# A change to a kernel

A Trainium2 kernel in raw Bass. Each change is traced through the code before it is run; then its result is given, and at the end why.

## The inputs

From the reference program:

~~~python
kernel_name = 'mk_hybrid_d1_jaxref_r4_a3fcd7'
~~~

The reference program's inputs, by name, type and shape:

~~~text
L0_attn_a_hidden_states: float32 [8, 512, 256]
L0_attn_a_Wq: float32 [256, 256]
L0_attn_a_bq: float32 [256]
L0_attn_a_Wk: float32 [256, 256]
L0_attn_a_bk: float32 [256]
L0_attn_a_Wv: float32 [256, 256]
L0_attn_a_bv: float32 [256]
L0_attn_a_Wo: float32 [256, 256]
L0_attn_a_bo: float32 [256]
L0_attn_b_conv_w: float32 [256, 1, 4]
L0_attn_b_conv_b: float32 [256]
L0_attn_b_x_proj_dt_w: float32 [64, 256]
L0_attn_b_dt_proj_w: float32 [256, 64]
L0_attn_b_dt_proj_b: float32 [256]
L0_attn_b_B_proj_w: float32 [16, 256]
L0_attn_b_C_proj_w: float32 [16, 256]
L0_attn_b_A_log: float32 [256, 16]
L0_attn_b_D_param: float32 [256]
L0_ffn_router_w: float32 [256, 8]
L0_ffn_w1: float32 [8, 256, 512]
L0_ffn_w3: float32 [8, 256, 512]
L0_ffn_w2: float32 [8, 512, 256]
~~~

## The kernel

This version passes the check below. Parts that the changes do not touch are left out, as marked.

~~~python
from contextlib import ExitStack
import concourse.bass as bass
from concourse import mybir
F32 = mybir.dt.float32
BF16 = mybir.dt.bfloat16
I32 = mybir.dt.int32
ALU = mybir.AluOpType
ACT = mybir.ActivationFunctionType
AX = mybir.AxisListType
P = 128
B, S, H = 8, 512, 256
NH, HD = 16, 16
T = B * S
NT = T // P
QT = S // P
HC = H // P
E, F = 8, 512
# ... lines 18 to 25 stand in the diff
MTILES = ROUTED // P + E - 1
MTILES += MTILES % 2
SPARE = MTILES - ROUTED // P
ROWS = E * CAP + SPARE * P
LB = 4
RB = 8
NS, RANK, TAPS = 16, 64, 4
BCR = 2 * NS
MASKED = -1e30
BIG = 3.0e38
LN_EXP = 'natural_log_exp_and_others'
MAGIC = 12582912.0
CF_ID, CF_TRI, CF_ONE = 0, P, 2 * P
CF_IOTA = 3 * P
CF_FRESH = CF_IOTA + QT * E
CF_REGION = CF_FRESH + QT * E
CF_PART = CF_REGION + E
CF_TB = CF_PART + 1
CF_N = CF_TB + MTILES * E
CB_ID, CB_MT, CB_MR, CB_SEL = 0, 128, 256, 384
CB_N = CB_SEL + BCR * P
def rows(v, n):
    return v.rearrange("(a n) -> a n", a=1).to_broadcast([P, n])
def build_attention(nc, sems, x, cf, cb, d, eps, way, rest, x_rest):
    ident = cf[:, CF_ID:CF_ID + P]
    ident_b = cb[:, CB_ID:CB_ID + P]
    mask_t = cb[:, CB_MT:CB_MT + P]
    mask_r = cb[:, CB_MR:CB_MR + P]
    KOFF = [0, 512, 896, 1152]
    PTW = 1280
    HG = 32
    with ExitStack() as ctx:
        def sb(name, shape, dt=F32):
            return ctx.enter_context(nc.sbuf_tensor(name, shape, dt))
        def ps(name, shape):
            return ctx.enter_context(nc.psum_tensor(name, shape, F32))
        used = []
        def sem(name):
            used.append(sems.enter_context(nc.semaphore(name)))
            return used[-1]
        wqkvo = sb("wqkvo", [P, 4, HC, H])
        qkbias = sb("qkbias", [P, 4])
        vbias = sb("vbias", [P, H])
        obias = sb("obias", [P, H])
        stats = sb("at_stats", [P, QT, 6])
        mv = sb("at_mv", [P, QT, 2])
        lnvar = sb("at_lnvar", [P, QT])
        rstd = sb("at_rstd", [P, QT])
        pause = sb("at_pause", [P, 1])
        xh = sb("at_xh", [P, QT, H])
        xT = sb("at_xT", [P, HC, S])
        qk32 = sb("qk32", [P, 4, S])
        parts = sb("parts", [P, SPLITS, 4, S], BF16)
        KS = [sb(f"KS{i}", [MROWS, NH, S], BF16) for i in range(2)]
        QS = [sb(f"QS{i}", [MROWS, NH, S], BF16) for i in range(2)]
        V = [sb(f"V{i}", [P, QT, NH, HG]) for i in range(2)]
        rowmax = sb("rowmax", [P, QT, NH])
        m32 = sb("m32", [NH, S])
        mparts = sb("mparts", [NH, SPLITS, S], BF16)
        probs = [sb(f"probs{i}", [P, PTW]) for i in range(4)]
        recip = sb("recip", [P, 2, QT, 4])
        oT = sb("oT", [P, S])
        attn = sb("attn", [P, QT, H])
        attnT = sb("attnT", [P, HC, S])
        scr = nc.dram_tensor("qk_parts", [2, SPLITS, 4, P, S], BF16).ap()
        sc = [ps(f"sc{i}", [P, 512]) for i in range(3)]
        mx = [ps(f"mx{i}", [P, 512]) for i in range(2)]
        O = ps("O", [P, 512])
        misc = [ps(f"misc{i}", [P, 512]) for i in range(2)]
        w_in = sem("w_in")
        ones_set = sem("ones_set")
        stat_done = sem("stat_done")
        var_ready = sem("var_ready")
        ln_done = sem("ln_done")
        rstd_ready = sem("rstd_ready")
        xh_ready = sem("xh_ready")
        xT_psum = sem("xT_psum")
        xT_ready = sem("xT_ready")
        qk_psum = sem("qk_psum")
        qk_evac = sem("qk_evac")
        qk_rest1 = sem("qk_rest1")
# ... lines 107 to 113 stand in the diff
        mx_read = sem("mx_read")
        mT_psum = sem("mT_psum")
        mT_evac = sem("mT_evac")
        m_rest1 = sem("m_rest1")
        m_part2 = sem("m_part2")
        m_part3 = sem("m_part3")
        m_stacked = sem("m_stacked")
        sc_psum = sem("sc_psum")
        exp_done = sem("exp_done")
        pv_done = sem("pv_done")
        oT_evac = sem("oT_evac")
        o_turned = sem("o_turned")
        recip_done = sem("recip_done")
        o_read = sem("o_read")
        aT_psum = sem("aT_psum")
        aT_evac = sem("aT_evac")
        wo_psum = sem("wo_psum")
        wo_sum = sem("wo_sum")
        wo_evac = sem("wo_evac")
        NW = 7
        way.begin(sems, ctx, [misc[1], misc[0]], misc[0], attnT)
        def schedule(eng, norm, project, values, maxima, attend):
            for b in range(2):
                norm(b)
                project(b, b)
                values(b, b)
            maxima(0, 0)
            attend(0, 0, True, True)
            with eng.Fori(0, (B - 4) // 2) as it:
                for par in range(2):
                    attend(2 * it + 1 + par, 1 - par, True, True)
            attend(B - 3, 1, True, True)
            attend(B - 2, 0, True, False)
            attend(B - 1, 1, False, False)
# ... lines 148 to 153 stand in the diff
            if slot < FIRST_SLOT:
                return range(0)
            a = (slot - FIRST_SLOT) * PER_SLOT
            return range(a, min(a + PER_SLOT, len(units)))
        block = ctx.enter_context(nc.Block())
        @block.sync
        def _(sp):
            for i, w in enumerate(("Wq", "Wk", "Wv", "Wo")):
                sp.dma_start(wqkvo[:, i], d[w].rearrange("(c p) n -> p c n", p=P)).then_inc(w_in, 16)
            sp.dma_start(qkbias[:, :], d["bqk"]).then_inc(w_in, 16)
            sp.dma_start(vbias[:, :], rows(d["bv"], H)).then_inc(w_in, 16)
            sp.dma_start(obias[:, :], rows(d["bo"], H)).then_inc(w_in, 16)
# ... lines 166 to 187 stand in the diff
                    sp.dma_start(QS[par][KROWS + s:KROWS + s + 1], mparts[:, s, :]).then_inc(m_stacked, 16)
            def norm(b):
                pass
            def project(b, par):
                store_parts(b, par)
                stack(b, par)
            def values(b, par):
                pass
            def attend(b, par, nxt, more):
                if nxt:
                    maxima(b + 1, 1 - par)
                if more:
                    store_parts(b + 2, par)
                    stack(b + 2, par)
            schedule(sp, norm, project, values, maxima, attend)
        @block.gpsimd
        def _(pool):
            def norm(b):
                pass
            def project(b, par):
                pass
            def values(b, par):
                pass
            def maxima(b, par):
                pool.wait_ge(mT_evac, b + 1)
                nc.gpsimd.tensor_tensor(m32[:, :], m32[:, :], mparts[:, 0, :], ALU.subtract).then_inc(m_rest1, 1)
                pool.wait_ge(m_part2, b + 1)
                nc.gpsimd.tensor_tensor(mparts[:, 2, :], m32[:, :], mparts[:, 1, :], ALU.subtract).then_inc(m_part3, 1)
            def attend(b, par, nxt, more):
                if not isinstance(b, int) or b >= 1:
                    way.scatter(pool, b - 1, 1 - par)
                if nxt:
                    maxima(b + 1, 1 - par)
            way.start_pool(pool)
            schedule(pool, norm, project, values, maxima, attend)
            way.scatter(pool, B - 1, (B - 1) % 2)
        @block.scalar
        def _(act):
            def norm(b):
                act.wait_ge(var_ready, b + 1)
                nc.scalar.activation(lnvar[:, :], mv[:, :, 1], ACT.Ln, bias=eps[:, 0:1]).then_inc(ln_done, 1)
                act.wait_ge(ln_done, b + 1)
                nc.scalar.activation(rstd[:, :], lnvar[:, :], ACT.Exp, scale=-0.5).then_inc(rstd_ready, 1)
            def turned(b):
                for c in range(HC):
                    act.wait_ge(xT_psum, HC * b + c + 1)
                    nc.scalar.copy(xT[:, c, :], misc[1 - c][:, :]).then_inc(xT_ready, 1)
            def queries_keys(b, js):
                if not isinstance(b, int) or b >= 1:
                    act.wait_ge(qk_part3, b)
                    act.wait_ge(parts_out, 16 * b)
                for j in js:
                    act.wait_ge(qk_psum, 4 * b + j + 1)
                    nc.scalar.activation(parts[:, 0, j, :], misc[1 - j % 2][:, :], ACT.Identity, bias=qkbias[:, j:j + 1])
                    nc.scalar.activation(qk32[:, j, :], misc[1 - j % 2][:, :], ACT.Identity, bias=qkbias[:, j:j + 1]).then_inc(qk_evac, 1)
            def project(b, par):
                turned(b)
                queries_keys(b, range(4))
            def values(b, par):
                pass
            def first_part(b):
                act.wait_ge(mT_psum, b + 1)
                if not isinstance(b, int) or b >= 1:
                    act.wait_ge(m_stacked, 16 * SPLITS * b)
                nc.scalar.mul(mparts[:, 0, :], misc[0][0:NH, :], -1.0)
                nc.scalar.mul(m32[:, :], misc[0][0:NH, :], -1.0).then_inc(mT_evac, 1)
            def second_part(b):
                act.wait_ge(m_rest1, b + 1)
                nc.scalar.copy(mparts[:, 1, :], m32[:, :]).then_inc(m_part2, 1)
            def maxima(b, par):
                first_part(b)
                second_part(b)
            def group_out(b, g):
                act.wait_ge(pv_done, NH * b + 4 * g + 4)
                if g or not isinstance(b, int) or b >= 1:
                    act.wait_ge(o_turned, NH // 4 * b + g)
                nc.scalar.copy(oT[:, :], O[:, :]).then_inc(oT_evac, 1)
            def attend(b, par, nxt, more):
                for h in range(NH):
                    if h >= 4 or not isinstance(b, int) or b >= 1:
                        act.wait_ge(pv_done, NH * b + h - 3)
                    for n, (c0, c1) in enumerate(((0, 512), (512, 896), (896, 1280))):
                        act.wait_ge(sc_psum, 3 * (NH * b + h) + n + 1)
                        nc.scalar.activation(probs[h % 4][:, c0:c1], sc[n][:, 0:c1 - c0], ACT.Exp,
                                             scale=HD ** -0.5).then_inc(exp_done, 1)
# ... lines 273 to 287 left out
                    if nxt and h == MAXIMA_SLOT:
                        first_part(b + 1)
                    if nxt and h == MAXIMA_SLOT + 1:
                        second_part(b + 1)
                group_out(b, NH // 4 - 1)
# ... lines 293 to 301 left out
        def _(dve):
# ... lines 303 to 321 left out
            def values(b, par):
                if not isinstance(b, int) or b >= 2:
                    dve.wait_ge(pv_done, NH * (b - 1))
                for n in range(2):
                    dve.wait_ge(v_psum, 2 * b + n + 1)
                    nc.vector.tensor_tensor(
                        V[par][:, 2 * n:2 * n + 2, :, 0:HD],
                        misc[1 - n][:, :].rearrange("p (i h e) -> p i h e", i=2, h=NH),
                        vbias[:, :].rearrange("p (a h e) -> p a h e", a=1, h=NH).to_broadcast([P, 2, NH, HD]),
                        ALU.add).then_inc(v_evac, 1)
            def unit(b, u):
                h, n, i = units[u]
                dve.wait_ge(mx_psum, len(units) * b + u + 1)
                nc.vector.tensor_reduce(rowmax[:, i, h:h + n], mx[u % 2][:, 0:n * (i + 1) * P].rearrange("p (h k) -> p h k", h=n),
                                        AX.X, ALU.max).then_inc(mx_read, 1)
            def split(b, step):
# ... lines 338 to 349 left out
            def project(b, par):
                for step in range(3):
                    split(b, step)
            def maxima(b, par):
                for u in range(len(units)):
                    unit(b, u)
            def group(b, g):
                o = misc[g % 2][:, :].rearrange("p (i h e) -> p i h e", i=QT, h=4)
                dve.wait_ge(o_turned, NH // 4 * b + g + 1)
                if g == 0 and (not isinstance(b, int) or b >= 1):
                    dve.wait_ge(aT_psum, HC * b)
                nc.vector.reciprocal(recip[:, g % 2], o[:, :, :, HD]).then_inc(recip_done, 1)
                dve.wait_ge(recip_done, NH // 4 * b + g + 1)
                a = attn[:, :, 64 * g:64 * g + 64].rearrange("p i (h e) -> p i h e", h=4)
                nc.vector.tensor_tensor(a, o[:, :, :, 0:HD],
                                        recip[:, g % 2].rearrange("p i (h a) -> p i h a", a=1).to_broadcast([P, QT, 4, HD]),
                                        ALU.mult).then_inc(o_read, 1)
            def attend(b, par, nxt, more):
                for h in range(NH):
                    if nxt:
# ... lines 370 to 375 left out
                    if more and h in SPLIT_SLOTS:
                        split(b + 2, SPLIT_SLOTS.index(h))
# ... lines 378 to 388 left out
                group(b, NH // 4 - 1)
                for n in range(2):
# ... lines 391 to 395 left out
                    nc.vector.tensor_tensor(
                        xb, xb, obias[:, :].rearrange("p (a e) -> p a e", a=1).to_broadcast([P, 2, H]),
                        ALU.add).then_inc(wo_sum, 1)
                if more:
                    values(b + 2, par)
            for i in range(2):
                nc.vector.memset(KS[i][KROWS:MROWS], 1.0).then_inc(ones_set, 1)
                nc.vector.memset(V[i][:, :, :, HD:HG], 0.0).then_inc(ones_set, 1)
                dve.wait_ge(ones_set, 3 * i + 2)
                nc.vector.memset(V[i][:, :, :, HD:HD + 1], 1.0).then_inc(ones_set, 1)
            dve.wait_ge(w_in, 16 * NW)
            way.start_dve(dve)
            schedule(dve, norm, project, values, maxima, attend)
            dve.wait_ge(wo_sum, 2 * B)
            way.stats(dve, B - 1)
            way.normalize(dve, B - 1, (B - 1) % 2)
            way.choose(dve, B - 1)
            way.place(dve, B - 1, (B - 1) % 2)
        @block.tensor
        def _(pe):
            def turn_tokens(b):
                pe.wait_ge(xh_ready, b + 1)
                if isinstance(b, int) and b < 2:
                    if b:
                        pe.wait_ge(v_evac, 2 * b)
                else:
                    pe.wait_ge(o_read, NH // 4 * (b - 2) + 2)
                for c in range(HC):
                    for i in range(QT):
                        last = nc.tensor.transpose(misc[1 - c][:, i * P:(i + 1) * P], xh[:, i, c * P:(c + 1) * P], ident)
                    last.then_inc(xT_psum, 1)
            def queries_keys(b, js):
                for j in js:
                    if j < 2:
                        pe.wait_ge(xT_ready, HC * b + 2)
                    else:
                        pe.wait_ge(qk_evac, 4 * b + j - 1)
                    for c in range(HC):
                        last = nc.tensor.matmul(misc[1 - j % 2][:, :], wqkvo[:, j // 2, c, (j % 2) * P:(j % 2 + 1) * P],
                                                xT[:, c, :], start=c == 0, stop=c == HC - 1)
                    last.then_inc(qk_psum, 1)
            def norm(b):
                pass
            def project(b, par):
                turn_tokens(b)
                queries_keys(b, range(4))
            def values(b, par):
                for n in range(2):
                    if isinstance(b, int) and b < 2:
                        pe.wait_ge(qk_evac, 4 * b + n + 3)
                    else:
                        pe.wait_ge(wo_evac, 2 * (b - 2) + n + 1)
                    for i in range(2):
                        for c in range(HC):
                            t = 2 * n + i
                            last = nc.tensor.matmul(misc[1 - n][:, i * H:(i + 1) * H], xT[:, c, t * P:(t + 1) * P],
                                                    wqkvo[:, 2, c, :], start=c == 0, stop=c == HC - 1)
                    last.then_inc(v_psum, 1)
            def unit(b, par, u):
                h0, n, i = units[u]
                if u >= 2 or not isinstance(b, int) or b >= 1:
                    pe.wait_ge(mx_read, len(units) * b + u - 1)
                w = (i + 1) * P
                for j in range(n):
                    nc.tensor.matmul(mx[u % 2][:, j * w:(j + 1) * w], QS[par][0:KROWS, h0 + j, i * P:w], KS[par][0:KROWS, h0 + j, 0:w],
                                     start=True, stop=False)
                    last = nc.tensor.matmul(mx[u % 2][:, j * w + i * P:(j + 1) * w], ident_b, mask_r, start=False, stop=True)
                last.then_inc(mx_psum, 1)
            def turn_maxima(b):
                pe.wait_ge(mx_read, len(units) * (b + 1))
                if isinstance(b, int) and b == 0:
                    pe.wait_ge(v_evac, 4)
                else:
                    pe.wait_ge(o_read, NH // 4 * b - 1)
                for i in range(QT):
# ... lines 471 to 478 stand in the diff
                for n, kts in enumerate(((0,), (1,), (2, 3))):
                    if n:
                        ahead(2)
                    if h >= 1 or not isinstance(b, int) or b >= 1:
                        pe.wait_ge(exp_done, 3 * (NH * b + h - 1) + n + 1)
                    at = 0
                    for kt in kts:
                        w = S - kt * P
                        nc.tensor.matmul(sc[n][:, at:at + w], KS[par][:, h, kt * P:(kt + 1) * P], QS[par][:, h, kt * P:S],
                                         start=True, stop=False)
                        last = nc.tensor.matmul(sc[n][:, at:at + P], ident_b, mask_t, start=False, stop=True)
                        at += w
                    last.then_inc(sc_psum, 1)
            def weigh(b, par, h0):
                pe.wait_ge(exp_done, 3 * (NH * b + h0 + 2))
                if h0 % 4 == 0 and (h0 or not isinstance(b, int) or b >= 1):
                    pe.wait_ge(oT_evac, NH // 4 * b + h0 // 4)
                for kt in range(QT):
                    for h in (h0, h0 + 1):
                        r = slice(HG * (h % 4), HG * (h % 4) + HG)
                        last = nc.tensor.matmul(O[r, kt * P:S], V[par][:, kt, h, :],
                                                probs[h % 4][:, KOFF[kt]:KOFF[kt] + S - kt * P],
                                                start=kt == 0, stop=kt == QT - 1, skip_group_check=True)
                last.then_inc(pv_done, 2)
            def turn_heads(b, g, more):
                pe.wait_ge(oT_evac, NH // 4 * b + g + 1)
                if g == 0:
                    if isinstance(b, int) and b == 0:
                        pe.wait_ge(v_evac, 4)
                    else:
                        pe.wait_ge(way.placed, b)
                elif g >= 2:
                    pe.wait_ge(o_read, NH // 4 * b + g - 1)
                    if more:
                        pe.wait_ge(qk_evac, 4 * (b + 2) + 4)
                for i in range(QT):
                    last = nc.tensor.transpose(misc[g % 2][:, i * P:(i + 1) * P], oT[:, i * P:(i + 1) * P], ident)
                last.then_inc(o_turned, 1)
# ... lines 517 to 527 stand in the diff
                    ahead(2)
                    if h and h % 2 == 0:
                        weigh(b, par, h - 2)
                    ahead(8)
                    if more and h == XT_SLOT:
                        turn_tokens(b + 2)
                    if more and h == Q_SLOT:
                        queries_keys(b + 2, range(2))
                    if more and h == K_SLOT:
                        queries_keys(b + 2, range(2, 4))
                    if not isinstance(b, int) or b >= 1:
                        if h == 1:
                            if nxt:
                                pe.wait_ge(v_evac, 2 * (b + 2))
                            else:
                                pe.wait_ge(wo_evac, 2 * b)
                            way.turn(pe, b - 1, 1 - par)
                        if h == 2:
                            way.logits(pe, b - 1)
                        if h == 4:
                            way.count(pe, b - 1)
                    if h % 4 == 1 and h > 1:
                        turn_heads(b, h // 4 - 1, more)
                    if nxt and h == MAXIMA_SLOT:
                        turn_maxima(b + 1)
                weigh(b, par, NH - 2)
                turn_heads(b, NH // 4 - 1, more)
                pe.wait_ge(o_read, NH // 4 * (b + 1))
                if nxt:
                    pe.wait_ge(mT_evac, b + 2)
                for c in range(HC):
                    for i in range(QT):
                        last = nc.tensor.transpose(misc[1 - c][:, i * P:(i + 1) * P], attn[:, i, c * P:(c + 1) * P], ident)
                    last.then_inc(aT_psum, 1)
                pe.wait_ge(aT_evac, HC * (b + 1))
                for n in range(2):
                    for i in range(2):
                        for c in range(HC):
                            t = 2 * n + i
                            last = nc.tensor.matmul(misc[1 - n][:, i * H:(i + 1) * H], attnT[:, c, t * P:(t + 1) * P],
                                                    wqkvo[:, 3, c, :], start=c == 0, stop=c == HC - 1)
                    last.then_inc(wo_psum, 1)
                if more:
                    values(b + 2, par)
            pe.wait_ge(w_in, 16 * NW)
            pe.wait_ge(ones_set, 6)
            pe.wait_ge(way.router_in, 16)
            schedule(pe, norm, project, values, maxima, attend)
            pe.wait_ge(wo_evac, 2 * B)
            way.turn(pe, B - 1, (B - 1) % 2)
            way.logits(pe, B - 1)
            way.count(pe, B - 1)
    return used + way.used
def normalize_on_act(nc, act, to, x, b, mv, rstd, minus, shift, step, count):
    nc.scalar.activation(minus[:, :], rstd[:, :], ACT.Identity, scale=-1.0).then_inc(step, 1)
    act.wait_ge(step, 2 * count + 1)
    for i in range(QT):
        last = nc.scalar.activation(shift[:, i:i + 1], mv[:, i, 0:1], ACT.Identity, scale=minus[:, i:i + 1])
    last.then_inc(step, 1)
    act.wait_ge(step, 2 * count + 2)
    for i in range(QT):
        last = nc.scalar.activation(to[:, i, :], x[:, QT * b + i, :], ACT.Identity, scale=rstd[:, i:i + 1],
                                    bias=shift[:, i:i + 1])
    return last
class Router:
    CHOOSE, PLACE = 12, 9
    def __init__(self, nc, keep_sems, keep, tag, x, cf, eps, zero, xs, scattered):
        def sb(name, shape, dt=F32):
            return keep.enter_context(nc.sbuf_tensor(f"{tag}_{name}", shape, dt))
        self.tag, self.zero, self.scattered = tag, zero, scattered
        self.router = sb("router", [P, HC, E])
        self.slots = [sb(f"slots{c}", [P, NT], I32) for c in range(2)]
        self.weights = [sb(f"weights{c}", [P, NT]) for c in range(2)]
        self.tile_expert = sb("tile_expert", [P, MTILES], I32)
# ... lines 602 to 605 left out
        self.router_in, self.step_end, self.pads_ready, self.pads_in, self.gap_ready, self.ratio_ready = (
            keep_sems.enter_context(nc.semaphore(f"{tag}_{name}"))
# ... lines 608 to 615 left out
        self.part = cf[:, CF_PART:CF_PART + 1]
        self.tiles = cf[:, CF_TB:CF_TB + MTILES * E].rearrange("p (t e) -> p t e", e=E)
    def begin(self, sems, ctx, turn_banks, logit_bank, xT=None):
        nc = self.nc
        def sb(name, shape, dt=F32):
            return ctx.enter_context(nc.sbuf_tensor(f"{self.tag}_{name}", shape, dt))
        def sem(name):
            self.used.append(sems.enter_context(nc.semaphore(f"{self.tag}_{name}")))
            return self.used[-1]
        self.used = []
# ... lines 626 to 633 left out
        self.xh = [sb(f"xh{i}", [P, QT, H]) for i in range(2)]
        self.xT = sb("xT", [P, HC, S]) if xT is None else xT
# ... lines 636 to 662 left out
    def end(self, ctx):
        nc = self.nc
        def sb(name, shape, dt=F32):
            return ctx.enter_context(nc.sbuf_tensor(f"{self.tag}_{name}", shape, dt))
# ... lines 667 to 701 left out
    def choose(self, dve, r):
# ... lines 703 to 708 left out
        def over_e(a):
            return a.rearrange("p (t a) -> p t a", a=1).to_broadcast([P, QT, E])
# ... lines 711 to 725 left out
    def place(self, dve, r, par):
# ... lines 727 to 737 left out
        then(nc.vector.tensor_tensor(self.run[:, :, :], self.run[:, :, :],
                                     self.free[:, :].rearrange("p (e a) -> p e a", a=1).to_broadcast([P, E, QT]), ALU.add))
# ... lines 740 to 752 left out
    def finish_dve(self, dve):
# ... lines 754 to 760 left out
        then(nc.vector.tensor_tensor(self.padf[:, :], self.free[:, :], self.part.to_broadcast([P, E]), ALU.add))
# ... lines 762 to 767 left out
        then(nc.vector.tensor_tensor(self.tcmp[:, :, :], self.tiles,
                                     self.ends[:, :].rearrange("p (a e) -> p a e", a=1).to_broadcast([P, MTILES, E]), ALU.is_ge))
# ... lines 770 to 773 left out
        then(nc.vector.tensor_tensor(self.cmp[:, :, :, :], self.slotr[:, :, :].rearrange("p c (t a) -> p c t a", a=1).to_broadcast(shape),
                                     self.region[:, 1:E].rearrange("p (a b e) -> p a b e", a=1, b=1).to_broadcast(shape), ALU.is_ge))
        then(nc.vector.tensor_tensor(self.cmp[:, :, :, :], self.cmp[:, :, :, :],
                                     self.delta[:, 0:E - 1].rearrange("p (a b e) -> p a b e", a=1, b=1).to_broadcast(shape), ALU.mult))
# ... lines 778 to 782 left out
        then(nc.vector.tensor_tensor(self.tcmp[:, :, :], self.tcmp[:, :, :],
                                     self.delta[:, :].rearrange("p (a e) -> p a e", a=1).to_broadcast([P, MTILES, E]), ALU.mult))
# ... lines 785 to 827 left out
    def _tick(self, n):
        return self.nc.gpsimd.tensor_tensor(self.tick[:, n:n + 1], self.part, self.part, ALU.mult)
# ... lines 830 to 849 left out
def build_experts(nc, sems, tag, cf, weights, weights_in, w_in, xs, ys, tile_expert, tile_row, stored):
    ident = cf[:, CF_ID:CF_ID + P]
    w1, w3, w2 = weights
    with ExitStack() as ctx:
        def sb(name, shape, dt=F32):
            return ctx.enter_context(nc.sbuf_tensor(f"{tag}_{name}", shape, dt))
        def ps(name, shape):
            return ctx.enter_context(nc.psum_tensor(f"{tag}_{name}", shape, F32))
        def sem(name):
            return sems.enter_context(nc.semaphore(f"{tag}_{name}"))
        xin = sb("xin", [P, LB, H])
# ... lines 861 to 864 left out
        yo = sb("yo", [P, LB, H])
# ... lines 866 to 887 left out
        def _(sp):
            for e in range(1, E):
                sp.wait_ge(w_in, 48 * e)
                for w, w_dram in zip(weights, weights_in):
                    sp.dma_start(w[:, e], w_dram[e].rearrange("(c p) f -> p c f", p=P)).then_inc(w_in, 16)
        @block.gpsimd
        def _(pool):
# ... lines 895 to 909 left out
        def _(act):
# ... lines 911 to 928 left out
        def _(dve):
            def put_out(it, t, par, n):
                dve.wait_ge(out_done, t + 1)
                nc.vector.tensor_copy(yo[:, n, :], out_p[par][:, 0:H]).then_inc(y_ready, 1)
# ... lines 933 to 955 left out
        def _(pe):
# ... lines 957 to 985 left out
            def down(t, par):
# ... lines 987 to 990 left out
                for c in range(FC):
                    last = nc.tensor.matmul(out_p[par][:, 0:H], hT[par][:, c, :], w2[:, e, c, :], start=c == 0, stop=c == FC - 1)
# ... lines 993 to 1013 left out
class Gather:
    def __init__(self, nc, sems, ctx, tag, x, ys, way, fetched):
        self.nc, self.x, self.ys, self.way, self.fetched = nc, x, ys, way, fetched
        self.got = ctx.enter_context(nc.sbuf_tensor(f"{tag}_got", [P, RB, 2, H], F32))
        self.first = sems.enter_context(nc.semaphore(f"{tag}_first"))
# ... lines 1019 to 1030 left out
    def add(self, dve, tiles):
        for t in tiles:
            dve.wait_ge(self.fetched[t % RB], 32 * (t // RB + 1))
            self.nc.vector.scalar_tensor_tensor(out=self.x[:, t, :], in0=self.got[:, t % RB, 0, :],
                                                scalar=self.way.weights[0][:, t:t + 1], in1=self.x[:, t, :],
                                                op0=ALU.mult, op1=ALU.add).then_inc(self.first, 1)
        for t in tiles:
            dve.wait_ge(self.first, t + 1)
# ... lines 1039 to 1041 left out
def build_combine(nc, sems, tag, x, ys, way, fetched, out):
    with ExitStack() as ctx:
        gather = Gather(nc, sems, ctx, tag, x, ys, way, fetched)
        written = sems.enter_context(nc.semaphore(f"{tag}_written"))
        block = ctx.enter_context(nc.Block())
        @block.gpsimd
        def _(pool):
            gather.fetch(pool, range(NT))
        @block.vector
        def _(dve):
# ... lines 1052 to 1054 left out
        def _(sp):
            for t in range(0, NT, 2):
                sp.wait_ge(gather.added, t + 2)
                sp.dma_start(out[:, t:t + 2, :], x[:, t:t + 2, :]).then_inc(written, 16)
            sp.wait_ge(written, 16 * (NT // 2))
def build_mamba(nc, sems, x, cf, cb_in, d, eps, ys, way1, fetched, way2):
    ident = cf[:, CF_ID:CF_ID + P]
    AHEAD = 4
    ones = cf[:, CF_ONE:CF_ONE + 1].rearrange("p (a t) -> p a t", a=1).to_broadcast([P, HC, S])
    with ExitStack() as ctx:
        def sb(name, shape, dt=F32):
            return ctx.enter_context(nc.sbuf_tensor(f"ma_{name}", shape, dt))
        def ps(name, shape):
            return ctx.enter_context(nc.psum_tensor(f"ma_{name}", shape, F32))
        def sem(name):
            return sems.enter_context(nc.semaphore(f"ma_{name}"))
# ... lines 1071 to 1073 left out
        wdt2 = sb("wdt2", [RANK, H])
# ... lines 1075 to 1087 left out
        xh = sb("xh", [P, QT, H])
        xp = sb("xp", [P, HC, TAPS - 1 + S])
        xc = [sb(f"xc{i}", [P, HC, S]) for i in range(2)]
        low = sb("low", [RANK, S])
        mag = sb("mag", [P, HC, S])
        ez = sb("ez", [P, HC, S])
        up = sb("up", [P, HC, S])
        pos = sb("pos", [P, HC, S])
        dt = [sb(f"dt{i}", [P, HC, S]) for i in range(2)]
        dtx = [sb(f"dtx{i}", [P, HC, S]) for i in range(2)]
        bc32 = sb("bc32", [SPLITS * BCR, S])
        bcs = [sb(f"bcs{i}", [SPLITS * BCR, S], BF16) for i in range(2)]
        dA = [sb(f"dA{i}", [P, HC, S]) for i in range(AHEAD)]
        dBx = [sb(f"dBx{i}", [P, HC, S]) for i in range(2)]
        hs = [sb(f"hs{i}", [P, HC, S]) for i in range(2)]
        hC = [sb(f"hC{i}", [P, HC, S]) for i in range(2)]
        yT = sb("yT", [P, HC, S])
# ... lines 1105 to 1164 left out
        def between(n, b, par, nxt, more, norm, prepare):
            if nxt and n in prepare:
# ... lines 1167 to 1171 left out
        def _(sp):
# ... lines 1173 to 1183 left out
        def _(pool):
# ... lines 1185 to 1198 left out
            def split(b, par):
# ... lines 1200 to 1202 left out
                r = slice(2 * BCR, 3 * BCR)
                nc.gpsimd.tensor_tensor(bcs[par][r], bc32[r], bcs[par][r], ALU.subtract).then_inc(bc_ready, 1)
                pool.wait_ge(bc_ready, b + 1)
            prepare = {0: split, 1: soft}
            def states(b, par, nxt, more):
                for n in range(2):
                    between(n, b, par, nxt, more, {}, prepare)
# ... lines 1210 to 1220 left out
        def _(act):
# ... lines 1222 to 1274 left out
            def states(b, par, nxt, more):
                act.wait_ge(dt_ready, b + 1)
                for n in range(NS):
# ... lines 1278 to 1283 left out
                    between(n, b, par, nxt, more, norm, prepare)
# ... lines 1285 to 1296 left out
        def _(dve):
# ... lines 1298 to 1323 left out
            def both(bank):
                return bank[:, :].rearrange("p (a t) -> p a t", a=1).to_broadcast([P, HC, S])
# ... lines 1326 to 1338 left out
            def read(b, par, n):
# ... lines 1340 to 1348 left out
            def states(b, par, nxt, more):
                for n in range(NS):
                    if n < NS - 1:
                        drive(b, par, n + 1)
                    read(b, par, n)
                    if n < NS - 1:
                        scan(b, par, n + 1)
                    between(n, b, par, nxt, more, norm, {})
# ... lines 1357 to 1370 left out
                if nxt:
# ... lines 1372 to 1379 left out
                if nxt:
# ... lines 1381 to 1392 left out
        def _(pe):
# ... lines 1394 to 1403 left out
            def conv(c):
                def step(b, par):
                    pe.wait_ge(xp_ready, HC * (b + 1))
                    for k in range(TAPS):
                        last = nc.tensor.matmul(pp[c][:, :], taps[:, c, k, :], xp[:, c, k:k + S], start=k == 0, stop=k == TAPS - 1)
# ... lines 1409 to 1446 left out
            def states(b, par, nxt, more):
                for n in range(NS):
                    if n < NS - 2:
                        spread_b(b, par, n + 2)
                    elif nxt:
# ... lines 1452 to 1454 left out
                    elif nxt:
                        spread_c(b + 1, 1 - par, 0)
                    between(n, b, par, nxt, more, {}, prepare)
                    add_up(b, par, n)
                    if not isinstance(b, int) or b >= 1:
                        if n == 12:
                            if nxt:
# ... lines 1462 to 1490 left out
def build_ffn(nc, sems, tag, cf, weights_in, xs, ys, way, stored):
    with ExitStack() as ctx:
        def sb(name, shape):
            return ctx.enter_context(nc.sbuf_tensor(f"{tag}_{name}", shape, F32))
        w1 = sb("w1", [P, E, HC, F])
        w3 = sb("w3", [P, E, HC, F])
        w2 = sb("w2", [P, E, FC, H])
        w_in = sems.enter_context(nc.semaphore(f"{tag}_w_in"))
        way.end(ctx)
        with nc.Block() as block:
            @block.vector
            def _(dve):
                way.finish_dve(dve)
            @block.scalar
            def _(act):
# ... lines 1506 to 1508 left out
            def _(sp):
                for w, w_dram in zip((w1, w3, w2), weights_in[1:]):
# ... lines 1511 to 1513 left out
def build_layers(nc, hidden, cf_in, cb_in, attention_in, mamba_in, ffn_in, out):
# ... lines 1515 to 1517 left out
    xs = nc.dram_tensor("expert_rows_in", [ROWS, H], F32).ap()
    ys = nc.dram_tensor("expert_rows_out", [MTILES * P, H], F32).ap()
    with ExitStack() as sems, ExitStack() as ctx:
        x = ctx.enter_context(nc.sbuf_tensor("x", [P, NT, H], F32))
        cf = ctx.enter_context(nc.sbuf_tensor("cf", [P, CF_N], F32))
        cb = ctx.enter_context(nc.sbuf_tensor("cb", [P, CB_SEL], BF16))
        eps = ctx.enter_context(nc.sbuf_tensor("eps", [P, 1], F32))
        zero = ctx.enter_context(nc.sbuf_tensor("zero", [P, 1, H], F32))
        x_rest = sems.enter_context(nc.semaphore("x_rest"))
        x_loaded = sems.enter_context(nc.semaphore("x_loaded"))
        zeroed = sems.enter_context(nc.semaphore("zeroed"))
        cleared = sems.enter_context(nc.semaphore("cleared"))
        pool_dmas = [(sems.enter_context(nc.semaphore(f"scattered_{tag}")),
                      [sems.enter_context(nc.semaphore(f"stored_{tag}_{i}")) for i in range(LB)],
                      [sems.enter_context(nc.semaphore(f"fetched_{tag}_{i}")) for i in range(RB)]) for tag in ("f1", "f2")]
        with nc.Block() as block:
            @block.sync
            def _(sp):
                sp.dma_start(cf[:, :], cf_in).then_inc(x_loaded, 16)
                sp.dma_start(x[:, 0:QT, :], x_in[:, 0:QT, :]).then_inc(x_loaded, 16)
                sp.dma_start(cb[:, 0:CB_SEL], cb_in[:, 0:CB_SEL]).then_inc(x_loaded, 16)
                sp.wait_ge(zeroed, 1)
                sp.dma_start(xs[E * CAP:ROWS].rearrange(token_major, p=P),
                             zero[:, :, :].to_broadcast([P, SPARE, H])).then_inc(cleared, 16)
                sp.wait_ge(x_loaded, 48)
            @block.vector
            def _(dve):
                nc.vector.memset(eps[:, :], EPS)
                nc.vector.memset(zero[:, :, :], 0.0).then_inc(zeroed, 1)
        def router(keep, tag, pool_dmas):
            return Router(nc, sems, keep, tag, x, cf, eps, zero, xs, pool_dmas[0])
        with ExitStack() as keep1, ExitStack() as keep2:
            way1 = router(keep1, "f1", pool_dmas[0])
            way2 = router(keep2, "f2", pool_dmas[1])
            with nc.Block() as block:
                @block.sync
                def _(sp):
                    for way in (way1, way2):
                        sp.dma_start(way.router[:, :, :], ffn_in[0].rearrange("(c p) e -> p c e", p=P)).then_inc(way.router_in, 16)
                    sp.wait_ge(cleared, 16)
            with ExitStack() as attention_sems:
                rest = [(x[:, QT:2 * QT, :], x_in[:, QT:2 * QT, :]), (x[:, 2 * QT:, :], x_in[:, 2 * QT:, :])]
                used = build_attention(nc, attention_sems, x, cf, cb, attention_in, eps, way1, rest, x_rest)
                with nc.Block() as block:
                    @block.gpsimd
                    def _(pool):
                        for s in used:
                            pool.sem_clear(s)
            build_ffn(nc, sems, "f1", cf, ffn_in, xs, ys, way1, pool_dmas[0][1])
            build_mamba(nc, sems, x, cf, cb_in, mamba_in, eps, ys, way1, pool_dmas[0][2], way2)
            build_ffn(nc, sems, "f2", cf, ffn_in, xs, ys, way2, pool_dmas[1][1])
            build_combine(nc, sems, "f2", x, ys, way2, pool_dmas[1][2], x_out)
def _tables(np, bf16):
    i = np.arange(P)
    cf = np.zeros((P, CF_N), np.float32)
    cf[:, CF_ID:CF_ID + P] = np.eye(P)
    cf[:, CF_TRI:CF_TRI + P] = i[:, None] < i[None, :]
    cf[:, CF_ONE:CF_ONE + P] = 1
    cf[:, CF_IOTA:CF_IOTA + QT * E] = np.tile(np.arange(E) - E, QT)
    cf[:, CF_FRESH:CF_FRESH + QT * E] = np.tile(np.arange(QT) > 0, E)
    cf[:, CF_REGION:CF_REGION + E] = np.arange(E) * CAP
    cf[:, CF_PART] = i
    cf[:, CF_TB:CF_TB + MTILES * E] = np.repeat(np.arange(MTILES) * P, E)
    cb = np.zeros((P, CB_N), bf16)
    cb[:, CB_ID:CB_ID + P] = np.eye(P)
    cb[:, CB_MT:CB_MT + P] = np.where(i[:, None] > i[None, :], MASKED, 0)
    cb[:, CB_MR:CB_MR + P] = np.where(i[None, :] > i[:, None], MASKED, 0)
    for r in range(BCR):
        for s in range(SPLITS):
            cb[s * BCR + r, CB_SEL + r * P:CB_SEL + (r + 1) * P] = 1
    return cf, cb
def kernel(**inputs):
    import ml_dtypes as _ml
    import numpy as _np
    import concourse.bacc as _bacc
    from concourse import mybir as _mybir
    from concourse.bass_utils import run_bass_kernel_spmd as _run
    a = {k: _np.asarray(v) for k, v in inputs.items()}
    def by_half(v):
        return v.reshape(HC, P).T
    at = {k: a["L0_attn_a_" + k] for k in ("Wq", "bq", "Wk", "bk", "Wv", "bv", "Wo", "bo")}
# ... lines 1599 to 1606 stand in the diff
        "BC_proj_w": _np.concatenate([ma["B_proj_w"], ma["C_proj_w"]] * SPLITS, 0).T,
        "A_log": ma["A_log"], "D_param": by_half(ma["D_param"]),
    }
    ffn = {k: a["L0_ffn_" + k] for k in ("router_w", "w1", "w3", "w2")}
    nc = _bacc.Bacc("TRN2", target_bir_lowering=False, num_devices=1)
    arrays = {}
    def dram(name, v):
        v = _np.ascontiguousarray(v)
        arrays[f"in_{name}_dram"] = v
        return nc.dram_tensor(f"in_{name}_dram", v.shape, _mybir.dt.from_np(v.dtype), kind="ExternalInput").ap()
    hidden_in = dram("hidden", a["L0_attn_a_hidden_states"])
    cf_in, cb_in = dram("cf", cf), dram("cb", cb)
    attention_in = {k: dram(k, v) for k, v in attention.items()}
    mamba_in = {k: dram(k, v) for k, v in mamba.items()}
    ffn_in = [dram(k, v) for k, v in ffn.items()]
    out = nc.dram_tensor("out_0_dram", (B, S, H), _mybir.dt.from_np(_np.dtype("float32")), kind="ExternalOutput").ap()
    build_layers(nc, hidden_in, cf_in, cb_in, attention_in, mamba_in, ffn_in, out)
    r = _run(nc, [arrays], core_ids=[0])
    return r.results[0]["out_0_dram"]
~~~

## The check

Each version is built for the chip and then run in the instruction-level simulator with its race detector on. The run must end, and the outputs must be finite and agree with the reference within bounds. A version can fail by a data race, a semaphore race, a deadlock, NaN or inf, wrong values, a read of memory that it has not written, or a refusal by the build. The simulator fills memory that was never written with NaN and refuses most reads of bytes that still belong to an earlier tile. The race detector takes semaphore waits and drains, with what follows from them, as order. Queue order serves between TensorE's matmuls and transposes, except in the row-tile case below; on another engine it does not order a compute instruction's write after an earlier compute instruction's read, whatever the distance. It also counts as data races, when nothing orders them, two engines on one PSUM bank and 32-partition quadrant, reads included; two matmuls from different row tiles of one tiling mode into one bank and quadrant; and two Pool instructions in which different Q7 cores both read or both write the same 16 partitions, the cores being counted from each operand's start partition. A wait on an engine's compute instruction covers its earlier compute instructions. Most reads of SBUF or PSUM bytes last written under another tensor's name are refused, padding included.

## Change 1, to the kernel above

~~~diff
--- before.py
+++ after.py
@@ -18,8 +18,8 @@
 FC = F // P
 EPS = 1e-5
 SPLITS = 3
-PAIRS = ((0, 0), (0, 1), (1, 0), (1, 1), (0, 2), (2, 0))
-KROWS = len(PAIRS) * HD
+QRUNS, KRUNS = ((0, 3), (0, 2), (0, 1)), (0, 1, 2)
+KROWS = sum(n for _, n in QRUNS) * HD
 MROWS = KROWS + SPLITS
 ROUTED = 2 * T
 CAP = T + P
@@ -107,7 +107,7 @@
         qk_part2 = sem("qk_part2")
         qk_part3 = sem("qk_part3")
         parts_out = sem("parts_out")
-        stacked = sem("stacked")
+        stacked = [sem(f"stacked{m}") for m in range(2)]
         v_psum = sem("v_psum")
         v_evac = sem("v_evac")
         mx_psum = sem("mx_psum")
@@ -148,6 +148,7 @@
         SPLIT_SLOTS = (13, 14, 15)
         NORM_SLOT, XT_SLOT, Q_SLOT, K_SLOT = 5, 10, 11, 12
         units = [(h + j, n, i) for h in range(0, NH, 4) for i, n in enumerate((4, 2, 1, 1)) for j in range(0, 4, n)]
+        HALF_UNITS = (0, len(units) // 2)
         FIRST_SLOT, PER_SLOT = 5, 5
         MAXIMA_SLOT = 14
         def unit_range(slot):
@@ -166,22 +167,29 @@
             for to, source in rest:
                 sp.dma_start(to, source).then_inc(x_rest, 16)
             def store_parts(b, par):
-                split, read = b + 1, 16 * 12 * (b - 1)
+                split, read = b + 1, 16 * 2 * len(QRUNS) * (b - 1)
                 sp.compute_val(read)
                 sp.wait_ge(qk_part3, split)
                 if not isinstance(b, int) or b >= 2:
-                    sp.wait_ge(stacked, read)
+                    sp.wait_ge(stacked[0], read)
+                    sp.wait_ge(stacked[1], read)
                 sp.dma_start(scr[par].rearrange("s j p t -> p s j t"), parts[:, :, :, :]).then_inc(parts_out, 16)
             def stack(b, par):
-                written, used = 16 * (b + 1), NH * (b - 1)
-                sp.compute_val(used)
+                written = 16 * (b + 1)
+                sp.compute_val(written)
                 sp.wait_ge(parts_out, written)
-                if not isinstance(b, int) or b >= 2:
-                    sp.wait_ge(pv_done, used)
-                for n, (kp, qp) in enumerate(PAIRS):
-                    r = slice(HD * n, HD * n + HD)
-                    sp.dma_start(QS[par][r], scr[par, qp, 0:2].rearrange("m (g e) t -> e (m g) t", e=HD)).then_inc(stacked, 16)
-                    sp.dma_start(KS[par][r], scr[par, kp, 2:4].rearrange("m (g e) t -> e (m g) t", e=HD)).then_inc(stacked, 16)
+                for m in range(2):
+                    if not isinstance(b, int) or b >= 2:
+                        sp.wait_ge(sc_psum, 3 * (NH * (b - 2) + 8 * (m + 1)))
+                    heads = slice(8 * m, 8 * m + 8)
+                    r = 0
+                    for (first, n), part in zip(QRUNS, KRUNS):
+                        q = scr[par, first:first + n, m].rearrange("s (e g) t -> s e (g t)", e=HD)
+                        k = scr[par, part:part + 1, 2 + m].rearrange("s (e g) t -> s e (g t)", e=HD)
+                        sp.dma_start(QS[par][r:r + n * HD, heads].rearrange("r g t -> r (g t)"), q).then_inc(stacked[m], 16)
+                        sp.dma_start(KS[par][r:r + n * HD, heads].rearrange("r g t -> r (g t)"),
+                                     k.to_broadcast([n, HD, 8 * S])).then_inc(stacked[m], 16)
+                        r += n * HD
             def maxima(b, par):
                 sp.wait_ge(m_part3, b + 1)
                 for s in range(SPLITS):
@@ -471,8 +479,9 @@
                     last = nc.tensor.transpose(misc[0][0:NH, i * P:(i + 1) * P], rowmax[:, i, :], ident)
                 last.then_inc(mT_psum, 1)
             def maxima(b, par):
-                pe.wait_ge(stacked, 16 * 12 * (b + 1))
                 for u in range(len(units)):
+                    if u in HALF_UNITS:
+                        pe.wait_ge(stacked[HALF_UNITS.index(u)], 16 * 2 * len(QRUNS) * (b + 1))
                     unit(b, par, u)
                 turn_maxima(b)
             def scores(b, par, h, ahead):
@@ -517,11 +526,11 @@
             def attend(b, par, nxt, more):
                 pe.wait_ge(m_stacked, 16 * SPLITS * (b + 1))
                 for h in range(NH):
-                    if nxt and h == FIRST_SLOT:
-                        pe.wait_ge(stacked, 16 * 12 * (b + 2))
                     todo = list(unit_range(h)) if nxt else []
                     def ahead(n):
                         for u in todo[:n]:
+                            if u in HALF_UNITS:
+                                pe.wait_ge(stacked[HALF_UNITS.index(u)], 16 * 2 * len(QRUNS) * (b + 2))
                             unit(b + 1, 1 - par, u)
                         del todo[:n]
                     scores(b, par, h, ahead)
@@ -1599,8 +1608,9 @@
     ma = {k: a["L0_attn_b_" + k] for k in ("conv_w", "conv_b", "x_proj_dt_w", "dt_proj_w", "dt_proj_b",
                                            "B_proj_w", "C_proj_w", "A_log", "D_param")}
     cf, cb = _tables(_np, _ml.bfloat16)
-    attention = {k: at[k].T for k in ("Wq", "Wk", "Wv", "Wo")}
-    attention.update(bqk=_np.concatenate([at["bq"], at["bk"]]).reshape(2 * HC, P).T, bv=at["bv"], bo=at["bo"])
+    by_dim = _np.arange(H).reshape(HC, NH // HC, HD).transpose(0, 2, 1).reshape(H)
+    attention = {"Wq": at["Wq"].T[:, by_dim], "Wk": at["Wk"].T[:, by_dim], "Wv": at["Wv"].T, "Wo": at["Wo"].T}
+    attention.update(bqk=_np.concatenate([at["bq"][by_dim], at["bk"][by_dim]]).reshape(2 * HC, P).T, bv=at["bv"], bo=at["bo"])
     mamba = {
         "conv_w": ma["conv_w"][:, 0], "conv_b": by_half(ma["conv_b"]), "x_proj_dt_w": ma["x_proj_dt_w"].T,
         "dt_proj_w": ma["dt_proj_w"].T, "dt_proj_b": by_half(ma["dt_proj_b"]),
~~~

### Trace

1. The hunks, in order.
   - Constants: `PAIRS` becomes `QRUNS`/`KRUNS`, and `KROWS` is recomputed from them.
   - Semaphores: `stacked` becomes two semaphores, one per half of the heads.
   - `HALF_UNITS` is new, over the list `units`.
   - SP `store_parts` and `stack`: counts, waits and DMA shapes from `scr` into `QS`/`KS`. The `pv_done` wait goes and a `sc_psum` wait comes.
   - PE `maxima`: one wait becomes two, by unit.
   - PE `attend`: the wait at `FIRST_SLOT` moves into `ahead`.
   - Host: columns of Wq, Wk and biases bq, bk are permuted by `by_dim`.

2. Constants. The old pairs (k,q) were 00, 01, 10, 11, 02, 20. The new runs give K0 with Q0,Q1,Q2; K1 with Q0,Q1; K2 with Q0. The six products are the same. `KROWS` = (3+2+1)·16 = 96 and `MROWS` = 99, both unchanged. The ones memset on `KS[i][KROWS:MROWS]` still starts at partition 96.

3. Host permutation. `arange(256).reshape(2, 8, 16).transpose(0, 2, 1)` puts original column m·128+g·16+e at m·128+e·8+g. After the projection, partition p of half m holds e = p//8, g = p%8. `stack` reads `"s (e g) t -> s e (g t)"` with e=16, so g=8, which matches. Could the biases stay in the old order? No: `at["bq"][by_dim], at["bk"][by_dim]` are permuted before `.reshape(2 * HC, P).T`. Column j of `qkbias` is therefore the same half and order as the weights. Wv, Wo and `bv` keep head order, and `V[par][:, kt, h, :]` is indexed by head h, which is still 8m+g.

4. DMA shapes. `scr` is [2, 3, 4, 128, 512].
   - `scr[par, 0:3, m]` is [3,128,512], with strides 262144, 512 and 1. After the split e has stride 4096; (g t) merges because g's stride 512 equals t's extent. The result is [3,16,4096].
   - The destination `QS[par][0:48, heads]` is [48,8,512] with inner strides 512 and 1, merged to [48,4096].
   - Row order is s·16+e on both sides. For K the source is [1,16,4096] broadcast to [3,16,4096], so rows repeat part 0 three times against Q0, Q1, Q2.
   - Run 1 fills rows 48–79 with K1 against Q0,Q1, and run 2 fills rows 80–95 with K2 against Q0. Index j is m for Q and 2+m for K, as `qk32[:, j]` orders them.

   Is a source of three dims against a destination of two accepted? The unchanged DMA `QS[par][KROWS + s:KROWS + s + 1]` from `mparts[:, s, :]` pairs [1,16,512] with [16,512], so dims need not match. Partitions on the SBUF side come from dim 0 alone, as the Trainium skill requires. It also permits a repeating source while forbidding a repeating destination; no destination element repeats here.

5. Semaphore totals. Each half gets 3 runs × 2 DMAs × 16 = 96 per batch, and `16 * 2 * len(QRUNS)` = 96. PE waits 96·(b+1) in `maxima` and 96·(b+2) in `attend` for batch b+1. `store_parts(b)` with b=2 waits 96 on both semaphores, which is batch 0 stacked; with b=7 it waits 576, which is batches 0–5. That guards the rewrite of `scr[par]`, whose last readers were batch b-2's stack DMAs. All of them are counted in one of the two semaphores.

6. Can batch 1's increments satisfy batch 0's wait? SP issues stack(0), then stack(1), with no wait on `stacked` between, while PE may sit at `stacked[0] >= 96`. The Trainium skill warns that HWDGE completion is not FIFO and that several DMAs sharing a semaphore can fill each other's count. The overlap is real, and it is more skewed now: the run sizes give k of 3, 2 and 16. The checked version had the identical overlap, 192 awaited with 384 issued on the same SP queue. That resemblance alone is not an ordering proof, so this remains as the residual risk. Later batches close: SP reaches stack(b+2) only after `sp.wait_ge(m_part3, b + 2)` for batch b+1. That follows `turn_maxima(b+1)`, hence both of PE's `stacked` waits.

7. The removed `pv_done` wait. It protected `QS[par]`/`KS[par]` of batch b-2. The readers are the mx units (rows 0–95) and the score matmuls (all rows); `weigh` reads only `V` and `probs`. The replacement is `sc_psum >= 3*(NH*(b-2)+8*(m+1))`.
   - For b=2, m=0: 24, which is heads 0–7 of batch 0 at three increments each. DMAs then write heads 0–7 only.
   - For m=1: 48, all heads.
   - For b=7: 264 and 288, batch 5 being the sixth batch and ending at 288.

   Each increment sits on the last matmul of its bank, and waiting on it covers earlier TensorE instructions. The mx units of batch b-2 are issued before `attend(b-2)` begins, so they are covered too.

8. Did the removed wait also guard the maxima rows? SP `maxima(b+1)` writes rows 96–98 of `QS[1-par]`, last read by scores of batch b-1. Earlier on SP, stack(b+1) waited for `sc_psum` 3·16·b, which is every score of batch b-1. For batches 0 and 1 there is no earlier reader. Order holds.

9. Units. Per group of four heads there are 1+2+4+4 = 11 units, 44 in all. Index 22 is the first unit of head 8, so `HALF_UNITS` = (0, 22) splits exactly at the half. Slot 5 takes units 0–4, slot 9 takes 20–24 and slot 13 takes 40–43. `ahead(2)` twice inside `scores`, then 2 and 8, empties each slot's list, so units 0 and 22 are both met before their half is read. By slot 14 both halves are known stacked, so next batch's scores need no further wait. In `maxima(0)` both waits occur as well.

10. Deadlock. In `attend(b)` SP waits for `sc_psum` of that same batch before stack(b+2). PE first needs that stack at slot 5 of `attend(b+1)`. The new threshold is met before the old one (all of `pv_done`), so no wait became later. PE's second wait needs only m=1 DMAs whose `sc_psum` condition lies in the previous attend. No cycle appears.

11. Build details. `written` takes the place of `used` in `compute_val`, which also accepted integers such as -192 before; -96 arises now. Symbolic expressions go straight into `wait_ge` elsewhere (`exp_done`), so the `sc_psum` expression is of a known kind. One extra semaphore is appended through `sem`, so `used` clears it. No SBUF or PSUM size changes.

12. Weighing. No certain fault was found. The riskiest new access is the half-wise overwrite of `QS`/`KS` while heads 8–15 are still being scored; `sp.wait_ge(sc_psum, 3 * (NH * (b - 2) + 8 * (m + 1)))` closes it. The residual doubts are the shared counts of batches 0 and 1 and the builder's handling of the [48,4096] against [3,16,4096] DMA. The forecast is a pass.

Verdict before the run: it passes the check (chance of passing: 83 in 100).

### Result

The version failed with a semaphore race.

~~~text
SemaphoreRace: SP (I-123) increments semaphore 157:stacked0 from 96 to 112 and is not ordered after PE (I-3749)'s wait for it >= 96, which can be met by SP (I-108) (incremented it to 16), SP (I-109) (incremented it to 32), SP (I-110) (incremented it to 48), SP (I-111) (incremented it to 64), SP (I-112) (incremented it to 80), SP (I-113) (incremented it to 96) and also by SP (I-109) (incremented it to 32), SP (I-110) (incremented it to 48), SP (I-111) (incremented it to 64), SP (I-112) (incremented it to 80), SP (I-113) (incremented it to 96) and this update: on hardware the wait may pass after either.
~~~

## Trying a fix

Step 6 found it: I-108 to I-113 are stack(0)'s six increments of `stacked[0]`, I-123 is stack(1)'s first, and PE's I-3749 is batch 0's wait for 96. stack(1) needs ordering after stack(0)'s increments, separately for each half; `stacked[1]` has the same slip.

~~~diff
--- before.py
+++ after.py
@@ -182,4 +182,6 @@
                     if not isinstance(b, int) or b >= 2:
                         sp.wait_ge(sc_psum, 3 * (NH * (b - 2) + 8 * (m + 1)))
+                    elif b == 1:
+                        sp.wait_ge(stacked[m], 16 * 2 * len(QRUNS))
                     heads = slice(8 * m, 8 * m + 8)
                     r = 0
~~~

SP now waits for all 96 of each half before issuing batch 1's DMAs on that semaphore, so every uncounted increment follows the counted ones. Later batches already follow PE's waits through `m_part3`. The awaited DMAs are already issued and need nothing further, so no cycle arises, and no total changes. The remaining risk is a second fault hidden behind this race, perhaps in the half-wise overwrite or the row layout. Chance of passing: 85 in 100.

The patched version passed the check.

The pass confirms that ordering stack(1) after stack(0)'s counted increments, half by half, is enough; the patched version was not run on a chip. The patch cures the fault and keeps the change's split into halves. The added `wait_ge` serves both halves, and neither half was tested alone.

## Why change 1 failed

The Trainium skill's DMA page says that on HWDGE the issuing sequencer writes 16 − k of a DMA's increments at once. With k = 3, 13 of the 16 increments of `stack(1)`'s first DMA are written at once, and nothing that the checker counts orders that DMA's increments after PE's wait or after `stack(0)`'s increments. Before the change both sides of these DMAs had an outermost 16, so k was 16; why the checker accepted that version is not shown. On a chip the early engines of a later DMA can fill a shared count with k = 16 too, where both DMAs are in flight.

The trace in hindsight. Step 6 reached the place, then wrote "The checked version had the identical overlap". Its counts for that version, 192 and 384, are right, but the overlap was not identical: the old sources and destinations had an outermost dimension of 16, while the slowest dimension above size 1 of the new sources is 3, 2 and 16, as step 6 itself noted when it called the overlap "more skewed".

The question was left as "residual risk" and step 12 ranked it below a pass, though no line closed it. The printed `store_parts` and `stack` skip their consumer waits for batch 1, and PE's first `stacked` wait comes after `project(1)`. Together with the k of 3 that step 6 gives, that was ground to forecast a semaphore race.

Step 6 was right that later batches close through `m_part3`: the patched version adds a wait for batch 1 alone, and it passed. The recounted totals in steps 5, 7 and 9 hold.

To carry over. When DMAs that share a counting semaphore are reshaped or split, recompute k for each, and check that a later batch's increments are ordered after the earlier batch's wait or after the increments which that wait counts. A shared count inherited from a passing version does not close that question.
